# A change to a kernel

A Trainium2 kernel in raw Bass. Each change is traced through the code before it is run; then its result is given, and at the end why.

## The inputs

The reference program's inputs, by name, type and shape:

~~~text
L0_attn_x: float32 [8, 1024, 128]
L0_attn_wq: float32 [128, 128]
L0_attn_wk: float32 [128, 128]
L0_attn_wv: float32 [128, 128]
L0_attn_wgq: float32 [128, 64]
L0_attn_wgk: float32 [128, 64]
L0_attn_wgv: float32 [128, 64]
L0_attn_r_out_w: float32 [64, 128]
L0_attn_gate_local_w: float32 [16, 8]
L0_attn_gate_remote_w: float32 [16, 8]
L0_attn_w_out: float32 [128, 128]
L0_ffn_kernel: bfloat16 [128, 128]
L0_ffn_input_scale: float32 [1]
L0_ffn_kernel_scale: float32 [1]
L0_ffn_bias: bfloat16 [128]
L1_attn_A: float32 [128, 128]
L1_attn_B: float32 [128, 128]
L1_attn_W_in: float32 [128, 128]
L1_attn_b_in: float32 [128]
L1_attn_W_gate: float32 [128, 128]
L1_attn_b_gate: float32 [128]
L1_attn_W_out: float32 [128, 128]
L1_attn_b_out: float32 [128]
L1_ffn_Wr: float32 [128, 8]
L1_ffn_br: float32 [8]
L1_ffn_W1: float32 [8, 128, 512]
L1_ffn_b1: float32 [8, 512]
L1_ffn_W2: float32 [8, 128, 512]
L1_ffn_b2: float32 [8, 512]
L1_ffn_W3: float32 [8, 512, 128]
L1_ffn_b3: float32 [8, 128]
~~~

## The kernel

This version passes the check below. Parts that the changes do not touch are left out, as marked.

~~~python
from contextlib import ExitStack
import concourse.bass as bass
from concourse import mybir
F32 = mybir.dt.float32
BF16 = mybir.dt.bfloat16
F16 = mybir.dt.float16
U32 = mybir.dt.uint32
ALU = mybir.AluOpType
ACT = mybir.ActivationFunctionType
AX = mybir.AxisListType
P = 128
B, S, D = 8, 1024, 128
NJ = S // P
# ... lines 14 to 31 stand in the diff
class Cut:
    def __init__(self, area):
        self.area, self.at = area, 0
    def take(self, n, dt=F32):
        words = n if dt == F32 else (n + 1) // 2
        words += words % 2
        v = self.area[:, self.at:self.at + words]
        self.at += words
        assert self.at <= WORK, self.at
        return v if dt == F32 else v.bitcast(dt)
class Memory:
    pass
class Arrays:
    def __init__(self, aps):
        (self.x, self.wq, self.wk, self.wv, self.wgq, self.wgk, self.wgv, self.r_out_w, self.gate_local_w,
         self.gate_remote_w, self.w_out, self.f_kernel, self.f_sin, self.f_sk, self.f_bias, self.A, self.B,
         self.W_in, self.b_in, self.W_gate, self.b_gate, self.W_out, self.b_out, self.Wr, self.br, self.W1, self.b1,
         self.W2, self.b2, self.W3, self.b3) = aps
def lay_out(nc, ctx):
    def sb(name, shape, dt=F32):
        return ctx.enter_context(nc.sbuf_tensor(name, shape, dt))
    m = Memory()
    m.X = sb("X", [P, NU, D])
# ... lines 55 to 61 left out
    m.Wst = mflat[:, 0:ef]
    m.W3s = mflat[:, ef:2 * ef].rearrange("p (e n) -> p e n", e=E)
    m.stats = sb("stats", [P, NU, 6])
    m.mv = sb("mv", [P, NU, 2])
    m.rstd = sb("rstd", [P, NU])
    m.nhalf = sb("nhalf", [P, NU])
    m.ident = sb("ident", [P, P])
# ... lines 69 to 81 left out
    m.wr = sb("wr", [P, E])
# ... lines 83 to 85 left out
    m.bcol = sb("bcol", [P, 3])
    m.bout = sb("bout", [P, D])
    m.fsc = sb("fsc", [P, 5])
    m.br = sb("br", [P, E])
    m.iota8 = sb("iota8", [P, E])
    m.routp = sb("routp", [LD, D])
    m.w5T = sb("w5T", [P, 6, D])
    m.fk = sb("fk", [P, D], BF16)
    m.fkq = sb("fkq", [P, D], BF16)
    m.fbias = sb("fbias", [P, D], BF16)
    m.b12 = sb("b12", [P, 2, NC4, E])
    m.st4 = sb("st4", [P, B, 6])
    m.mv4 = sb("mv4", [P, B, 2])
    m.tick = sb("tick", [P, 2])
    m.rstd4 = sb("rstd4", [P, B])[:, :]
    m.gkbd = sb("gkbd", [LD, B, LH, NL])
    m.b3bd = m.gkbd[:, 0:2, :, :].rearrange("p b h n -> p (b h n)")
    m.gvx = sb("gvx", [P, B * NC4, 2, 9])
    m.glr = sb("glr", [P, NU, 2 * H])
    m.psum = ctx.enter_context(nc.psum_tensor("psum", [P, 8 * 512], F32))
    m.ps = [m.psum[:, 512 * n:512 * (n + 1)] for n in range(8)]
    return m
def setup(nc, ctx, m, a):
    s_w = ctx.enter_context(nc.semaphore("s_w"))
# ... lines 110 to 112 left out
    m.s_x = [ctx.enter_context(nc.semaphore(f"s_x{j}")) for j in range(NJ)]
# ... lines 114 to 116 left out
    m.b12r = c.take(2 * DFF)[0:E].rearrange("p (n d) -> p n d", n=2)
# ... lines 118 to 120 left out
    def rowb(v):
        return v.rearrange("(o n) -> o n", o=1).broadcast_to([P, v.shape[0]])
    for dst, src in ((m.wq, a.wq), (m.wk, a.wk), (m.wv, a.wv), (m.wgq, a.wgq), (m.wgk, a.wgk), (m.wgv, a.wgv),
                     (m.rout, a.r_out_w), (m.fk, a.f_kernel), (m.wr, a.Wr)):
# ... lines 125 to 144 left out
    with nc.Block() as block:
# ... lines 146 to 151 left out
        def _(act):
            for dst, src in loads:
                act.dma_start(dst, src).then_inc(s_w, 16)
        @block.gpsimd
        def _(e):
            done = [0]
            def step(ins):
                ins.then_inc(s_const, 1)
                done[0] += 1
                e.wait_ge(s_const, done[0])
# ... lines 162 to 180 left out
        def _(e):
            done = [0]
            def step(ins):
                ins.then_inc(s_dve, 1)
                done[0] += 1
                e.wait_ge(s_dve, done[0])
# ... lines 187 to 200 left out
            e.wait_ge(s_w, 16 * len(loads))
# ... lines 202 to 223 left out
        def _(e):
            e.wait_ge(s_const, m.const_ident)
            e.wait_ge(s_w, 16 * len(loads))
# ... lines 227 to 245 left out
MOMENTS = 6
def moments(e, s_step, before, st, mean, ve):
    n = [0]
    def step(ins):
        ins.then_inc(s_step, 1)
        n[0] += 1
        e.wait_ge(s_step, before + n[0])
    m1, q1, m2, q2 = (st[:, :, k] for k in (1, 2, 4, 5))
    step(e.tensor_tensor(mean, m1, m2, ALU.subtract))
    step(e.scalar_tensor_tensor(ve, mean, 0.25, mean, ALU.mult, ALU.mult))
    step(e.tensor_tensor(q1, q1, q2, ALU.add))
    step(e.scalar_tensor_tensor(ve, q1, 1.0 / D, ve, ALU.mult, ALU.add))
    step(e.tensor_tensor(mean, m1, m2, ALU.add))
    e.tensor_scalar(mean, mean, 0.5, None, ALU.mult)
    step(e.tensor_scalar(ve, ve, EPS, None, ALU.add))
    assert n[0] == MOMENTS
def norm_all(nc, ctx, m, a):
    def sem(name):
        return ctx.enter_context(nc.semaphore(name))
    s_st, s_var, s_rs = sem("ln1_stats"), sem("ln1_var"), sem("ln1_rstd")
# ... lines 266 to 271 left out
    with nc.Block() as block:
# ... lines 273 to 319 left out
        def _(e):
            def turn(j, k):
                e.wait_ge(s_xn, j + 1)
                for h in range(2):
                    if not isinstance(j, int) or j >= 2:
                        e.wait_ge(s_cp, 2 * (j - 2) + h + 1)
                    for b in range(HALF):
                        last = e.transpose(m.ps[2 * k + h][:, D * b:D * (b + 1)], xn[k][:, HALF * h + b, :], m.ident[:, :])
                    last.then_inc(s_tr, 1)
# ... lines 329 to 349 left out
def wait(e, semaphore, value):
    if not isinstance(value, int) or value > 0:
        e.wait_ge(semaphore, value)
def skewed(e, front, back, n, peeled=1):
    def body(t):
        front(2 * t + 1, 1)
        back(2 * t, 0)
        front(2 * t + 2, 0)
        back(2 * t + 1, 1)
# ... lines 359 to 366 left out
def local_attention(nc, ctx, m, a):
    def sem(name):
        return ctx.enter_context(nc.semaphore("local_" + name))
    s_xd, s_qkg, s_kt, s_gt, s_qx, s_v, s_vx, s_ones = (sem(n) for n in ("windows", "qkg", "k", "gates", "q", "v", "v_kept", "ones"))
    s_sc, s_sm, s_mx, s_sub, s_exp = (sem(n) for n in ("scores", "masked", "max", "shifted", "exp"))
    s_t, s_ptd, s_pta, s_pv, s_rec, s_o = (sem(n) for n in ("turned", "turned_dve", "turned_act", "pv", "norm", "out"))
# ... lines 373 to 387 left out
    with nc.Block() as block:
# ... lines 389 to 408 left out
        def _(e):
            def turn(i, k):
                e.wait_ge(s_exp, 2 * i + k + 1)
                for r in range(2):
                    if k == 0:
                        wait(e, s_pta if r else s_ptd, 2 * i)
                    else:
                        e.wait_ge(s_pta if r else s_ptd, 2 * i + 1)
                    for b in range(NB):
                        last = e.transpose(bank_t[r][:, P * b:P * b + P],
                                           Pr[:, NB * k + b, 2 * r:2 * r + 2, :].rearrange("p g k -> p (g k)"), m.ident[:, :])
                    last.then_inc(s_t, 1)
# ... lines 421 to 471 left out
        def _(e):
# ... lines 473 to 483 left out
            def front(i, v, var):
# ... lines 485 to 494 left out
                for n in range(4):
                    e.wait_ge(s_sc, 4 * i + n + 1)
                    wait(e, s_exp, 2 * (i - 1))
                    half = slice(2 * (n % 2), 2 * (n % 2) + 2)
# ... lines 499 to 574 left out
def latent_attention(nc, ctx, m, a):
    def sem(name):
        return ctx.enter_context(nc.semaphore("latent_" + name))
    s_gq, s_gqk, s_sc, s_sm, s_mx, s_sub, s_exp = (sem(n) for n in ("q", "q_kept", "scores", "masked", "max", "shifted", "exp"))
    s_t, s_pt, s_pv, s_rec, s_lat, s_t2, s_lt, s_rm, s_gr = (sem(n) for n in ("turned", "turned_kept", "pv", "recip", "normed", "out_turned", "out_kept", "remote", "gated"))
    s_mix, s_t3, s_mt, s_wo, s_x, s_st = (sem(n) for n in ("mixed", "mix_turned", "mix_kept", "projected", "added", "stats"))
# ... lines 581 to 599 left out
    bq, bs, bw, bt, bo, b2, br, b3 = m.ps
    with nc.Block() as block:
        @block.tensor
        def _(e):
# ... lines 604 to 610 left out
            def turn(u, k, j):
                e.wait_ge(s_exp, u + 1)
                wait(e, s_pt, u)
                for n in range(4):
                    last = e.transpose(bt[:, P * n:P * n + P], Pl[k % 2][:, P * n:P * n + P], m.ident[:, :])
                last.then_inc(s_t, 1)
# ... lines 617 to 642 left out
        def _(e):
# ... lines 644 to 659 left out
            def gate(u, k, j):
# ... lines 661 to 665 left out
            def add(u, k, j):
                e.wait_ge(s_wo, u + 1)
                e.tensor_tensor(m.X[:, u, :], m.X[:, u, :], bw[:, 0:D], ALU.add).then_inc(s_x, 1)
            def stat(u, k, j):
                e.wait_ge(s_x, u + 1)
                e.bn_stats(m.stats[:, u, :], m.X[:, u, :]).then_inc(s_st, 1)
# ... lines 672 to 693 left out
        def _(e):
# ... lines 695 to 710 left out
            def keep_mix(u, k, j):
                e.wait_ge(s_t3, u + 1)
                wait(e, s_wo, u - 1)
                e.copy(finT[k % 2], b3[:, 0:P]).then_inc(s_mt, 1)
            pipeline(e, [(0, keep_q), (1, exps), (3, keep_pt), (5, keep_out), (7, keep_mix)], NU, W, 2 * W)
def ffn(nc, ctx, m, a):
    def sem(name):
        return ctx.enter_context(nc.semaphore("ffn_" + name))
    s_mo, s_rs, s_n, s_q, s_t, s_qt, s_y, s_y1, s_y2, s_x, s_st = (
        sem(n) for n in ("moments", "rstd", "normed", "rounded", "turned", "turned_kept", "product", "scaled", "biased", "added", "stats"))
# ... lines 721 to 730 left out
    with nc.Block() as block:
        @block.vector
        def _(e):
            moments(e, s_mo, 0, m.stats[:, :, :], m.mv[:, :, 0], m.mv[:, :, 1])
            e.wait_ge(s_rs, 1)
            per = [0]
            def rounded(i, k, j):
# ... lines 738 to 742 left out
                def step(ins):
                    ins.then_inc(s_n, 1)
                    n[0] += 1
                    e.wait_ge(s_n, FFN_STEPS * i + n[0])
# ... lines 747 to 752 left out
            def stat(i, k, j):
                e.wait_ge(s_x, i + 1)
                for b in range(B):
                    last = e.bn_stats(m.stats[:, B * i + b, :], m.X[:, B * i + b, :])
                last.then_inc(s_st, 1)
            pipeline(e, [(0, rounded), (2, stat)], NJ, 2, 2)
            e.wait_ge(s_st, NJ)
            moments(e, s_mo, MOMENTS, m.stats[:, :, :], m.mv[:, :, 0], m.mv[:, :, 1])
        @block.gpsimd
        def _(e):
            e.wait_ge(s_mo, MOMENTS)
            e.tensor_tensor(m.rstd[:, :], m.mv[:, :, 1], m.nhalf[:, :], ALU.pow).then_inc(s_rs, 1)
            def bias(i, k, j):
                e.wait_ge(s_y1, 2 * i + 2)
                wait(e, s_x, i - 1)
                e.tensor_tensor(y2[k].rearrange("p (b n) -> p b n", b=B), y1[k].rearrange("p (b n) -> p b n", b=B),
                                m.fbias[:, :].rearrange("p (o n) -> p o n", o=1).broadcast_to([P, B, D]), ALU.add).then_inc(s_y2, 1)
                e.wait_ge(s_y2, i + 1)
                x = m.X[:, bass.ds(B * i, B), :]
                e.tensor_tensor(x, x, y2[k].rearrange("p (b n) -> p b n", b=B), ALU.add).then_inc(s_x, 1)
            pipeline(e, [(1, bias)], NJ, 2, 2)
            e.wait_ge(s_mo, 2 * MOMENTS)
            e.tensor_tensor(m.rstd[:, :], m.mv[:, :, 1], m.nhalf[:, :], ALU.pow).then_inc(s_rs, 1)
            e.wait_ge(s_rs, 2)
        @block.tensor
        def _(e):
            def turn(i, k, j):
                e.wait_ge(s_q, i + 1)
                wait(e, s_qt, i - 1)
                for b in range(B):
                    last = e.transpose(m.ps[k][:, :].bitcast(BF16)[:, P * b:P * b + P], qb[k][:, D * b:D * b + D], m.identb[:, :])
                last.then_inc(s_t, 1)
# ... lines 785 to 794 left out
        def _(e):
            def keep(i, k, j):
                e.wait_ge(s_t, i + 1)
                wait(e, s_y, 2 * (i - 1))
                e.copy(qT[k], m.ps[k][:, :].bitcast(BF16)).then_inc(s_qt, 1)
            def scale(i, k, j):
                wait(e, s_y2, i - 1)
                for h in range(2):
                    e.wait_ge(s_y, 2 * i + h + 1)
                    e.activation(y1[k][:, 512 * h:512 * h + 512], m.ps[2 + 2 * k + h][:, :], ACT.Copy, scale=m.fsc[:, 4:5]).then_inc(s_y1, 1)
            pipeline(e, [(0, keep), (1, scale)], NJ, 2, 2)
FFN_STEPS = 10
def split_weights(nc, ctx, m, a):
    s_in = ctx.enter_context(nc.semaphore("experts_loaded"))
    s_w3 = ctx.enter_context(nc.semaphore("experts_down_loaded"))
    s_z = ctx.enter_context(nc.semaphore("b3_zeros"))
    s_hi, s_lo = (ctx.enter_context(nc.semaphore(n)) for n in ("experts_high", "experts_low"))
    st = m.Wst.rearrange("p (e f) -> p e f", e=E)
    with nc.Block() as block:
        @block.sync
        def _(sp):
            sp.dma_start(st, a.W1.rearrange("e d f -> d e f")).then_inc(s_in, 16)
            for c in range(NC4):
                sp.dma_start(m.W3s[:, :, D * c:D * c + D], a.W3[:, P * c:P * c + P, :].rearrange("e p n -> p e n")).then_inc(s_w3, 16)
            sp.wait_ge(s_z, 1)
            for b in range(B):
                sp.dma_start(m.b3bd[E * b:E * (b + 1), D * b:D * (b + 1)], a.b3).then_inc(s_w3, 16)
            sp.wait_ge(s_lo, 1)
            sp.dma_start(st, a.W2.rearrange("e d f -> d e f")).then_inc(s_in, 16)
            sp.wait_ge(s_w3, 16 * (NC4 + B))
        @block.gpsimd
        def _(e):
            e.memset(m.b3bd, 0.0).then_inc(s_z, 1)
        @block.scalar
        def _(e):
            for n, hi in enumerate((m.W1h, m.W2h)):
                e.wait_ge(s_in, 16 * n + 16)
                e.copy(hi, st).then_inc(s_hi, 1)
        @block.vector
        def _(e):
            for n, (hi, lo) in enumerate(((m.W1h, m.W1l), (m.W2h, m.W2l))):
                e.wait_ge(s_hi, n + 1)
                e.tensor_tensor(lo, st, hi, ALU.subtract).then_inc(s_lo, 1)
# ... lines 838 to 866 stand in the diff
    ix = c.take(B * E).bitcast(U32).rearrange("p (b e) -> p b e", b=B)
    ixf = c.take(B * 2).rearrange("p (b e) -> p b e", b=B)
    ws = c.take(B * 2).rearrange("p (b e) -> p b e", b=B)
    eq = [c.take(B * E).rearrange("p (b e) -> p b e", b=B) for _ in range(2)]
    cwp = c.take(P)
    cw = cwp[:, 0:B * E].rearrange("p (b e) -> p b e", b=B)
    cwT = c.take(P)[0:B * E]
# ... lines 874 to 944 stand in the diff
                            e.matmul(bA[ch % 2], m.W1l[:, x, f], xh, start=False, stop=True).then_inc(s_a, 1)
                            wait(e, s_h, two_back(g, ch, fresh))
                            e.matmul(bB[ch % 2], m.W2h[:, x, f], xh, start=True, stop=False)
                            e.matmul(bB[ch % 2], m.W2h[:, x, f], xl, start=False, stop=False)
# ... lines 949 to 1078 stand in the diff
                            e.wait_ge(s_sa, 4 * g_ + ch + 1)
                            wait(e, s_w3, two_back(g_, ch, fresh))
# ... lines 1081 to 1152 stand in the diff
            with e.Fori(0, NJ) as j:
# ... lines 1154 to 1160 stand in the diff
        m = lay_out(nc, ctx)
        m.out = out
        a = Arrays(arrays)
        for stage in stages:
            stage(nc, ctx, m, a)
        if dump:
            dump(nc, ctx, m)
_INS = {"x": "L0_attn_x", "wq": "L0_attn_wq", "wk": "L0_attn_wk", "wv": "L0_attn_wv", "wgq": "L0_attn_wgq",
# ... lines 1169 to 1173 left out
        "Wr": "L1_ffn_Wr", "br": "L1_ffn_br", "W1": "L1_ffn_W1", "b1": "L1_ffn_b1", "W2": "L1_ffn_W2",
# ... lines 1175 to 1190 left out
~~~

## The check

Each version is built for the chip and then run in the instruction-level simulator with its race detector on. The run must end, and the outputs must be finite and agree with the reference within bounds. A version can fail by a data race, a semaphore race, a deadlock, NaN or inf, wrong values, a read of memory that it has not written, or a refusal by the build. The simulator fills memory that was never written with NaN and refuses most reads of bytes that still belong to an earlier tile.

## Change 1, to the kernel above

~~~diff
--- before.py
+++ after.py
@@ -14,18 +14,22 @@
 NU = NJ * B
 H, HD = 16, 8
 HG, HH = 4, 4
+E, DFF = 8, 512
 WIN = 32
 NB = P // WIN
 KW = 2 * WIN
 XW = P + WIN
 LH, LD, NL = 8, 64, 64
 CHUNK = S // NL
-E, DFF = 8, 512
 NC4 = DFF // P
 EPS = 1e-5
 NEG = -1.0e30
 ISQ = float(1.0 / (8.0 ** 0.5))
-STEPS = 8
+STEPS = 7
+FIRST = P - STEPS * 2 * E
+PARTS = 5
+POST_TURN, POST_LOGITS, POST_GAP, POST_SHARES = 5, 9, 12, 14
+KP = 10
 HALF = 4
 N5 = HALF * P
 WORK = 14592
@@ -838,29 +842,33 @@
 def scan_and_experts(nc, ctx, m, a):
     def sem(name):
         return ctx.enter_context(nc.semaphore("x_" + name))
-    s_n3, s_t3, s_x3, s_pi, s_in, s_pg, s_g, s_c, s_u = (sem(n) for n in ("normed", "turned", "xT", "in_proj", "inp", "gate_proj", "gate", "carry", "drive"))
+    s_n3, s_t3, s_x3, s_pi, s_in, s_pg, s_g, s_gl, s_c = (
+        sem(n) for n in ("normed", "turned", "xT", "in_proj", "inp", "gate_proj", "gate_tanh", "gate_links", "carry"))
+    s_gc, s_k2, s_cb, s_u = (sem(n) for n in ("gate_moved", "carry_links", "carry_moved", "drive"))
     s_ch, s_th, s_r = (sem(n) for n in ("step_product", "step_tanh", "step_state"))
-    s_a, s_sa, s_b, s_h, s_w3, s_yd = (sem(n) for n in ("up_a", "silu", "up_b", "hidden", "down", "summed"))
-    s_S, s_po, s_xo, s_st, s_mo, s_rs, s_n4, s_t4, s_x4f, s_x4, s_pr, s_lg, s_d, s_w, s_k, s_cw, s_tc, s_ct, s_pb, s_xb = (
-        sem(n) for n in ("states", "out_proj", "residual", "stats4", "moments4", "rstd4", "normed4", "turned4", "xT4", "parts4", "logits_raw",
+    s_a, s_sa, s_b, s_h, s_w3, s_ys, s_yd = (
+        sem(n) for n in ("up_a", "silu", "up_b", "hidden", "down", "weighed", "summed"))
+    s_bo, s_S, s_po, s_xo, s_mo, s_rs, s_n4, s_t4, s_x4f, s_x4, s_pr, s_d, s_w, s_k, s_cw, s_tc, s_ct, s_pb, s_xb = (
+        sem(n) for n in ("out_biased", "states", "out_proj", "residual", "moments4", "rstd4", "normed4", "turned4", "xT4", "parts4",
                          "logits", "gap", "gap_tanh", "chain", "shares", "shares_turned", "shares_kept", "bias_sum", "biased"))
     s_out, s_z, s_tk = sem("written"), sem("zeroed"), sem("tick_zeroed")
     c = Cut(m.work)
     w = B * P
-    n3 = c.take(w).rearrange("p (b d) -> p b d", b=B)
-    x3T = c.take(w)
-    Sx = x3T.rearrange("p (b t) -> p b t", b=B)
-    inp = c.take(w)
-    inpv = inp.rearrange("p (b t) -> p b t", b=B)
+    n4 = c.take(w).rearrange("p (b d) -> p b d", b=B)
+    Sx = c.take(w).rearrange("p (b t) -> p b t", b=B)
     g = c.take(w)
     gv = g.rearrange("p (b t) -> p b t", b=B)
-    tmp = c.take(w)
+    inpN, gN, CN = [m.Wst[:, n * w:(n + 1) * w] for n in range(3)]
+    n3 = c.take(N5).rearrange("p (b d) -> p b d", b=HALF)
+    x3 = c.take(N5)
+    tmp = c.take(N5)
     Cb = c.take(B * (P + 1)).rearrange("p (b t) -> p b t", b=B)
     R = c.take(B * (P + 1)).rearrange("p (b t) -> p b t", b=B)
     x4f = c.take(w)
     x4h, x4l = c.take(w, F16), c.take(w, F16)
-    sa = [c.take(512) for _ in range(2)]
-    hb = [c.take(512) for _ in range(2)]
+    sa = [c.take(N5) for _ in range(2)]
+    hb = [c.take(N5) for _ in range(2)]
+    yw = c.take(N5)
     th = [c.take(B) for _ in range(2)]
     lg = c.take(B * E).rearrange("p (b e) -> p b e", b=B)
     mx8 = c.take(B * E).rearrange("p (b e) -> p b e", b=B)
@@ -874,71 +882,119 @@
     U = m.psum[:, 0:1024]
     bU, bA, bB, bY, bZ = m.ps[0:2], m.ps[2:4], m.ps[4:6], m.ps[6], m.ps[7]
     AT, BT, WinT, WgT, WoT = (m.w5T[:, n, :] for n in range(5))
-    XR = 2 * MOMENTS
     def rounds(e, round_):
-        round_(0, True, False)
-        with e.Fori(1, NJ) as j:
-            round_(j, True, True)
-        round_(NJ, False, True)
-    def halves(e, j, body, flush):
+        round_(0, True, False, True)
+        with e.Fori(1, NJ - 1) as j:
+            round_(j, True, True, True)
+        round_(NJ - 1, True, True, False)
+        round_(NJ, False, True, False)
+    def halves(e, j, body, flush, ahead):
+        def turn(h, x, fresh, part):
+            body(16 * (j - 1) + 8 * h + x, FIRST + STEPS * (8 * h + x), h, x, fresh, part)
         with e.Fori(0, 2) as h:
-            body(16 * (j - 1) + 8 * h, 16 * j + 8 * h, h, 0, True)
-            with e.Fori(1, E) as x:
-                body(16 * (j - 1) + 8 * h + x, 16 * j + 8 * h + x, h, x, False)
+            written = PARTS if ahead else 1
+            for x in range(written):
+                turn(h, x, x == 0, x if ahead else None)
+            with e.Fori(written, E) as x:
+                turn(h, x, False, None)
             flush(16 * (j - 1) + 8 * h + 7, h)
     def two_back(g, ch, fresh):
         return 4 * g if fresh and ch == 0 else 4 * g + ch - 1
     with nc.Block() as block:
         @block.tensor
         def _(e):
-            def pre(j):
-                wait(e, s_h, 64 * (j - 1))
-                wait(e, s_yd, 16 * (j - 1))
-                e.wait_ge(s_n3, j + 1)
-                for h in range(2):
-                    for b in range(HALF):
-                        last = e.transpose(bA[h][:, P * b:P * b + P], n3[:, HALF * h + b, :], m.ident[:, :])
-                    last.then_inc(s_t3, 1)
-                for h in range(2):
-                    e.wait_ge(s_x3, 2 * j + h + 1)
-                    e.matmul(bB[h], WinT, x3T[:, 512 * h:512 * h + 512], start=True, stop=True).then_inc(s_pi, 1)
-                for h in range(2):
-                    e.wait_ge(s_in, 2 * j + h + 1)
-                    e.matmul(bA[h], WgT, inp[:, 512 * h:512 * h + 512], start=True, stop=True).then_inc(s_pg, 1)
-                for h in range(2):
-                    e.matmul(bU[h], BT, inpv.rearrange("p b t -> p t b")[:, 64 * h:64 * h + 64, :], start=True, stop=True)
-                e.wait_ge(s_c, j + 1)
-                for h in range(2):
-                    last = e.matmul(bU[h], AT, Cb[:, :, 0:P].rearrange("p b t -> p t b")[:, 64 * h:64 * h + 64, :], start=False, stop=True, skip_group_check=True)
-                last.then_inc(s_u, 1)
-            def step(T, t, s):
-                wait(e, s_r, T + s)
-                e.matmul(U[:, bass.ds(B * (t + s), B)], AT, R[:, :, bass.ds(t + s, 1)].rearrange("p b o -> p (b o)"),
+            def turned(q, h):
+                e.wait_ge(s_n3, q + 1)
+                wait(e, s_g, q)
+                for b in range(HALF):
+                    last = e.transpose(bZ[:, P * b:P * b + P], n3[:, b, :], m.ident[:, :])
+                last.then_inc(s_t3, 1)
+            def in_proj(q, h):
+                e.wait_ge(s_x3, q + 1)
+                e.matmul(bZ, WinT, x3, start=True, stop=True).then_inc(s_pi, 1)
+            def gate_proj(q, h):
+                e.wait_ge(s_in, q + 1)
+                e.matmul(bZ, WgT, inpN[:, bass.ds(N5 * h, N5)], start=True, stop=True).then_inc(s_pg, 1)
+            parts = {1: turned, 2: in_proj, 3: gate_proj}
+            def step(j, t):
+                wait(e, s_r, P * j + t)
+                if isinstance(t, int) and t == 0:
+                    e.wait_ge(s_u, j + 1)
+                e.matmul(U[:, bass.ds(B * t, B)], AT, R[:, :, bass.ds(t, 1)].rearrange("p b o -> p (b o)"),
                          start=False, stop=True, skip_group_check=True).then_inc(s_ch, 1)
-            def down(g, x, ch):
+            def start(j, scan, post):
+                if scan:
+                    wait(e, s_th, P * j)
+                    e.wait_ge(s_in, 2 * j + 2)
+                    for h in range(2):
+                        e.matmul(bU[h], BT, inpN.rearrange("p (b t) -> p t b", b=B)[:, 64 * h:64 * h + 64, :], start=True, stop=True)
+                if post:
+                    wait(e, s_h, 64 * (j - 1))
+                    wait(e, s_sa, 64 * (j - 1))
+                    e.wait_ge(s_S, j)
+                    for h in range(2):
+                        for b in range(HALF):
+                            last = e.matmul(bA[h][:, D * b:D * b + D], Sx[:, HALF * h + b, :], WoT, start=True, stop=True)
+                        last.then_inc(s_po, 1)
+                if scan:
+                    e.wait_ge(s_cb, j + 1)
+                    for h in range(2):
+                        last = e.matmul(bU[h], AT, Cb[:, :, 0:P].rearrange("p b t -> p t b")[:, 64 * h:64 * h + 64, :], start=False, stop=True, skip_group_check=True)
+                    last.then_inc(s_u, 1)
+            def turn4(j, h):
+                e.wait_ge(s_n4, 2 * (j - 1) + h + 1)
+                for b in range(HALF):
+                    last = e.transpose(bB[h][:, P * b:P * b + P], n4[:, HALF * h + b, :], m.ident[:, :])
+                last.then_inc(s_t4, 1)
+            def logits(j):
+                e.wait_ge(s_x4f, 2 * j)
+                wait(e, s_g, 2 * j + 2) if not isinstance(j, int) or j < NJ - 1 else e.wait_ge(s_g, 2 * NJ)
+                for b in range(B):
+                    last = e.matmul(bZ[:, E * b:E * b + E], x4f[:, P * b:P * b + P], m.wr[:, :], start=True, stop=True)
+                last.then_inc(s_pr, 1)
+            def turn_shares(j):
+                e.wait_ge(s_cw, j)
+                wait(e, s_ys, 16 * (j - 1))
+                e.transpose(bY[:, 0:P], cwp, m.ident[:, :]).then_inc(s_tc, 1)
+            def bias_sum(j):
+                e.wait_ge(s_ct, j)
+                e.matmul(bY, cwT, m.b3bd[:, 0:N5], start=True, stop=True)
+                e.matmul(bZ, cwT, m.b3bd[:, N5:2 * N5], start=True, stop=True).then_inc(s_pb, 1)
+            def down(g, x, ch, new):
                 e.wait_ge(s_h, 4 * g + ch + 1)
                 if ch == 0:
-                    wait(e, s_yd, g)
-                for n in range(HALF):
-                    last = e.matmul(bY[:, D * n:D * n + D], hb[ch % 2][:, P * n:P * n + P], m.W3s[:, x, D * ch:D * ch + D],
-                                    start=(ch == 0 and n == 0), stop=(ch == NC4 - 1), skip_group_check=True)
+                    if new is not None:
+                        e.wait_ge(s_xb, new)
+                    wait(e, s_ys, g)
+                for b in range(HALF):
+                    last = e.matmul(bY[:, D * b:D * b + D], hb[ch % 2][:, P * b:P * b + P],
+                                    m.W3s[:, bass.ds(x, 1), D * ch:D * ch + D].rearrange("p o n -> p (o n)"),
+                                    start=ch == 0, stop=True, skip_group_check=ch > 0)
                 last.then_inc(s_w3, 1)
-            def round_(j, scan, moe):
-                if scan:
-                    pre(j)
-                def body(g, T, h, x, fresh):
-                    for s in range(STEPS):
-                        if scan:
-                            step(8 * T, 64 * h + 8 * x, s)
+            def round_(j, scan, moe, ahead):
+                start(j, scan, moe)
+                beside = {POST_TURN: lambda: turn4(j, 0), POST_TURN + 1: lambda: turn4(j, 1), POST_LOGITS: lambda: logits(j),
+                          POST_SHARES: lambda: turn_shares(j), FIRST - 1: lambda: bias_sum(j)}
+                for t in range(FIRST):
+                    if scan:
+                        step(j, t)
+                    if moe and t in beside:
+                        beside[t]()
+                def body(g, t, h, x, fresh, part):
+                    for s in range(8):
+                        if scan and s < STEPS:
+                            step(j, t + s)
+                        ch = s // 2
+                        if part in parts and s == 5:
+                            parts[part](2 * (j + 1) + h, h)
                         if not moe:
                             continue
-                        ch = s // 2
                         f = slice(P * ch, P * ch + P)
-                        xh, xl = x4h[:, bass.ds(512 * h, 512)], x4l[:, bass.ds(512 * h, 512)]
+                        xh, xl = x4h[:, bass.ds(N5 * h, N5)], x4l[:, bass.ds(N5 * h, N5)]
                         if s % 2 == 0:
                             if fresh and s == 0:
                                 e.wait_ge(s_x4, j)
-                                e.wait_ge(s_xb, j)
+                                e.wait_ge(s_xo, 2 * j)
                             wait(e, s_sa, two_back(g, ch, fresh))
                             e.matmul(bA[ch % 2], m.W1h[:, x, f], xh, start=True, stop=False)
                             e.matmul(bA[ch % 2], m.W1h[:, x, f], xl, start=False, stop=False)
@@ -949,130 +1005,232 @@
                         else:
                             e.matmul(bB[ch % 2], m.W2l[:, x, f], xh, start=False, stop=True).then_inc(s_b, 1)
                             if ch > 0:
-                                down(g, x, ch - 1)
+                                down(g, x, ch - 1, j if fresh else None)
                             elif not fresh:
-                                down(g - 1, x - 1, NC4 - 1)
+                                down(g - 1, x - 1, NC4 - 1, None)
                 def flush(g, h):
                     if moe:
-                        down(g, E - 1, NC4 - 1)
-                halves(e, j, body, flush)
-                if scan:
-                    post(j)
-            def post(j):
-                wait(e, s_h, 64 * j)
-                wait(e, s_yd, 16 * j)
-                e.wait_ge(s_S, j + 1)
-                for h in range(2):
-                    for b in range(HALF):
-                        last = e.matmul(bA[h][:, D * b:D * b + D], Sx[:, HALF * h + b, :], WoT, start=True, stop=True)
-                    last.then_inc(s_po, 1)
-                e.wait_ge(s_n4, j + 1)
-                for h in range(2):
-                    for b in range(HALF):
-                        last = e.transpose(bB[h][:, P * b:P * b + P], n3[:, HALF * h + b, :], m.ident[:, :])
-                    last.then_inc(s_t4, 1)
-                e.wait_ge(s_x4f, 2 * j + 2)
-                for b in range(B):
-                    last = e.matmul(bZ[:, E * b:E * b + E], x4f[:, P * b:P * b + P], m.wr[:, :], start=True, stop=True)
-                last.then_inc(s_pr, 1)
-                e.wait_ge(s_cw, j + 1)
-                e.transpose(bY[:, 0:P], cwp, m.ident[:, :]).then_inc(s_tc, 1)
-                e.wait_ge(s_ct, j + 1)
-                e.wait_ge(s_xo, 2 * j + 2)
-                for h in range(2):
-                    last = e.matmul(bA[h], cwT, m.b3bd[:, 512 * h:512 * h + 512], start=True, stop=True)
-                last.then_inc(s_pb, 1)
+                        down(g, E - 1, NC4 - 1, None)
+                halves(e, j, body, flush, ahead)
+            for h in range(2):
+                for part in (1, 2, 3):
+                    parts[part](h, h)
             rounds(e, round_)
         @block.scalar
         def _(e):
             e.preload_act_table_set("silu_and_others")
-            def pre(j):
-                for h in range(2):
-                    e.wait_ge(s_t3, 2 * j + h + 1)
-                    if h == 0:
-                        wait(e, s_po, 2 * j)
-                    e.copy(x3T[:, 512 * h:512 * h + 512], bA[h]).then_inc(s_x3, 1)
-                for h in range(2):
-                    e.wait_ge(s_pi, 2 * j + h + 1)
-                    e.activation(inp[:, 512 * h:512 * h + 512], bB[h], ACT.Identity, bias=m.bcol[:, 0:1]).then_inc(s_in, 1)
-                for h in range(2):
-                    e.wait_ge(s_pg, 2 * j + h + 1)
-                    e.activation(g[:, 512 * h:512 * h + 512], bA[h], ACT.Tanh, bias=m.bcol[:, 2:3], scale=0.5).then_inc(s_g, 1)
-            def round_(j, scan, moe):
+            def keep_x(q, h):
+                e.wait_ge(s_t3, q + 1)
+                wait(e, s_pi, q)
+                e.copy(x3, bZ).then_inc(s_x3, 1)
+            def keep_inp(q, h):
+                e.wait_ge(s_pi, q + 1)
+                e.activation(inpN[:, bass.ds(N5 * h, N5)], bZ, ACT.Identity, bias=m.bcol[:, 0:1]).then_inc(s_in, 1)
+            def keep_gate(q, h):
+                e.wait_ge(s_pg, q + 1)
+                e.activation(gN[:, bass.ds(N5 * h, N5)], bZ, ACT.Tanh, bias=m.bcol[:, 2:3], scale=0.5).then_inc(s_g, 1)
+            parts = {1: keep_x, 2: keep_inp, 3: keep_gate}
+            def step(j, t, k):
+                e.wait_ge(s_ch, P * j + t + 1)
+                e.activation(th[k], U[:, bass.ds(B * t, B)], ACT.Tanh).then_inc(s_th, 1)
+            def keep4(j, h):
+                e.wait_ge(s_t4, 2 * (j - 1) + h + 1)
+                wait(e, s_pr, j - 1)
+                e.copy(x4f[:, N5 * h:N5 * h + N5], bB[h]).then_inc(s_x4f, 1)
+            def gap(j):
+                e.wait_ge(s_d, j)
+                e.activation(ws[:, :, 0], ws[:, :, 1], ACT.Tanh, scale=0.5).then_inc(s_w, 1)
+            def keep_shares(j):
+                e.wait_ge(s_tc, j)
+                e.copy(cwT, bY[0:B * E, 0:P]).then_inc(s_ct, 1)
+            def round_(j, scan, moe, ahead):
                 if scan:
-                    pre(j)
-                def body(g_, T, h, x, fresh):
-                    for s in range(STEPS):
-                        if scan:
-                            e.wait_ge(s_ch, 8 * T + s + 1)
-                            e.activation(th[s % 2], U[:, bass.ds(B * (64 * h + 8 * x + s), B)], ACT.Tanh).then_inc(s_th, 1)
+                    e.wait_ge(s_c, 2 * j + 2)
+                    wait(e, s_r, P * j)
+                    e.copy(g, gN).then_inc(s_gc, 1)
+                beside = {POST_TURN + 1: lambda: keep4(j, 0), POST_TURN + 2: lambda: keep4(j, 1), POST_GAP: lambda: gap(j),
+                          POST_SHARES + 1: lambda: keep_shares(j)}
+                for t in range(FIRST):
+                    if scan:
+                        step(j, t, t % 2)
+                    if moe and t in beside:
+                        beside[t]()
+                def body(g_, t, h, x, fresh, part):
+                    for s in range(8):
+                        if scan and s < STEPS:
+                            step(j, t + s, s % 2)
                         if moe and s % 2 == 0:
                             ch = s // 2
                             e.wait_ge(s_a, 4 * g_ + ch + 1)
                             wait(e, s_h, two_back(g_, ch, fresh))
                             e.activation(sa[ch % 2], bA[ch % 2], ACT.Silu, bias=m.b12[:, 0, ch, bass.ds(x, 1)]).then_inc(s_sa, 1)
-                halves(e, j, body, lambda g_, h: None)
-                if scan:
-                    post(j)
-            def post(j):
-                for h in range(2):
-                    e.wait_ge(s_t4, 2 * j + h + 1)
-                    e.copy(x4f[:, 512 * h:512 * h + 512], bB[h]).then_inc(s_x4f, 1)
-                e.wait_ge(s_d, j + 1)
-                e.activation(ws[:, :, 0], ws[:, :, 1], ACT.Tanh, scale=0.5).then_inc(s_w, 1)
-                e.wait_ge(s_tc, j + 1)
-                e.copy(cwT, bY[0:B * E, 0:P]).then_inc(s_ct, 1)
+                        if part in parts and s == 7:
+                            parts[part](2 * (j + 1) + h, h)
+                halves(e, j, body, lambda g_, h: None, ahead)
+            for h in range(2):
+                for part in (1, 2, 3):
+                    parts[part](h, h)
             rounds(e, round_)
         @block.gpsimd
         def _(e):
             e.memset(R[:, :, 0:1], 0.0).then_inc(s_z, 1)
             e.memset(Cb[:, :, 0:1], 0.0).then_inc(s_z, 1)
             e.memset(cwp, 0.0).then_inc(s_z, 1)
-            with e.Fori(0, NJ) as j:
-                e.wait_ge(s_mo, MOMENTS * (j + 1))
-                e.tensor_tensor(m.rstd4, m.mv4[:, :, 1], m.nhalf[:, 0:B], ALU.pow).then_inc(s_rs, 1)
+            def gates(q, h):
+                half = bass.ds(N5 * h, N5)
+                e.wait_ge(s_g, q + 1)
+                e.tensor_scalar(gN[:, half], gN[:, half], 0.5, 0.5, ALU.mult, ALU.add).then_inc(s_gl, 1)
+                e.wait_ge(s_gl, 2 * q + 1)
+                e.tensor_tensor(tmp, gN[:, half], inpN[:, half], ALU.mult).then_inc(s_gl, 1)
+                e.wait_ge(s_gl, 2 * q + 2)
+                e.tensor_tensor(CN[:, half], inpN[:, half], tmp, ALU.subtract).then_inc(s_c, 1)
+            def round_(j, scan, moe, ahead):
+                if moe:
+                    e.wait_ge(s_mo, MOMENTS * j)
+                    e.tensor_tensor(m.rstd4, m.mv4[:, :, 1], m.nhalf[:, 0:B], ALU.pow).then_inc(s_rs, 1)
+                if scan:
+                    e.wait_ge(s_n3, 2 * j + 2)
+                    u8 = m.X[:, bass.ds(B * j, B), :]
+                    e.tensor_tensor(u8, u8, m.bout[:, :].rearrange("p (o n) -> p o n", o=1).broadcast_to([P, B, D]), ALU.add).then_inc(s_bo, 1)
+                def summed(g_, h, x):
+                    e.wait_ge(s_ys, g_ + 1)
+                    e.wait_ge(s_xb, j)
+                    e.wait_ge(s_yd, g_) if not isinstance(g_, int) or g_ > 0 else None
+                    xh = m.X[:, bass.ds(B * (j - 1) + HALF * h, HALF), :]
+                    e.tensor_tensor(xh, xh, yw.rearrange("p (b n) -> p b n", b=HALF), ALU.add).then_inc(s_yd, 1)
+                def body(g_, t, h, x, fresh, part):
+                    if moe and not fresh:
+                        summed(g_ - 1, h, x - 1)
+                    if part == 4:
+                        gates(2 * (j + 1) + h, h)
+                halves(e, j, body, (lambda g_, h: summed(g_, h, E - 1)) if moe else (lambda g_, h: None), ahead)
+            for h in range(2):
+                gates(h, h)
+            rounds(e, round_)
         @block.vector
         def _(e):
             e.wait_ge(s_z, 3)
             e.memset(m.tick[:, :], 0.0).then_inc(s_tk, 1)
             e.wait_ge(s_tk, 1)
-            def pre(j):
-                if isinstance(j, int) and j == 0:
-                    pass
-                else:
-                    wait(e, s_t4, 2 * j)
-                for b in range(B):
-                    u = B * j + b
-                    last = e.tensor_scalar(n3[:, b, :], m.X[:, u, :], m.mv[:, u, 0:1], m.rstd[:, bass.ds(u, 1)], ALU.subtract, ALU.mult)
-                last.then_inc(s_n3, 1)
-                if not isinstance(j, int):
-                    e.tensor_copy(Cb[:, :, 0:1], Cb[:, :, P:P + 1])
-                    e.tensor_copy(R[:, :, 0:1], R[:, :, P:P + 1]).then_inc(s_k, 1)
-                    e.wait_ge(s_k, KP * j)
-                e.wait_ge(s_g, 2 * j + 2)
-                e.tensor_scalar(g, g, 0.5, 0.5, ALU.mult, ALU.add).then_inc(s_k, 1)
-                e.wait_ge(s_k, KP * j + 1)
-                e.tensor_tensor(tmp, g, inp, ALU.mult).then_inc(s_k, 1)
-                e.wait_ge(s_k, KP * j + 2)
-                e.tensor_tensor(Cb[:, :, 1:P + 1], inpv, tmp.rearrange("p (b t) -> p b t", b=B), ALU.subtract).then_inc(s_c, 1)
-            def round_(j, scan, moe):
+            def normed(j, q, h, b):
+                u = B * j + HALF * h + b
+                if b == 0:
+                    wait(e, s_t3, q)
+                last = e.tensor_scalar(n3[:, b, :], m.X[:, u, :], m.mv[:, u, 0:1], m.rstd[:, bass.ds(u, 1)], ALU.subtract, ALU.mult)
+                if b == HALF - 1:
+                    last.then_inc(s_n3, 1)
+            def step(j, t, k):
+                e.wait_ge(s_th, P * j + t + 1)
+                if isinstance(t, int) and t == 0:
+                    e.wait_ge(s_gc, j + 1)
+                e.tensor_tensor(R[:, :, bass.ds(t + 1, 1)].rearrange("p b o -> p (b o)"), th[k],
+                                gv[:, :, bass.ds(t, 1)].rearrange("p b o -> p (b o)"), ALU.mult).then_inc(s_r, 1)
+            def start(j, scan, post):
+                if post:
+                    e.wait_ge(s_r, P * j)
+                    wait(e, s_po, 2 * (j - 1))
+                    wait(e, s_cb, j)
+                    e.tensor_tensor(Sx, R[:, :, 1:P + 1], Cb[:, :, 1:P + 1], ALU.add).then_inc(s_S, 1)
                 if scan:
-                    pre(j)
-                def summed(g_, h, x):
+                    if post:
+                        e.tensor_copy(Cb[:, :, 0:1], Cb[:, :, P:P + 1])
+                        e.tensor_copy(R[:, :, 0:1], R[:, :, P:P + 1]).then_inc(s_k2, 1)
+                        e.wait_ge(s_k2, j)
+                        e.wait_ge(s_S, j)
+                    e.wait_ge(s_c, 2 * j + 2)
+                    e.tensor_copy(Cb[:, :, 1:P + 1], CN.rearrange("p (b t) -> p b t", b=B)).then_inc(s_cb, 1)
+                if post:
+                    e.wait_ge(s_bo, j)
+                    for h in range(2):
+                        e.wait_ge(s_po, 2 * (j - 1) + h + 1)
+                        xh = m.X[:, bass.ds(B * (j - 1) + HALF * h, HALF), :]
+                        e.tensor_tensor(xh, xh, bA[h].rearrange("p (b n) -> p b n", b=HALF), ALU.add).then_inc(s_xo, 1)
+            def ending(j):
+                n = [0]
+                iota = m.iota8[:, :].rearrange("p (o n) -> p o n", o=1).broadcast_to([P, B, E])
+                def link(ins):
+                    ins.then_inc(s_k, 1)
+                    n[0] += 1
+                    e.wait_ge(s_k, KP * (j - 1) + n[0])
+                def tick():
+                    e.tensor_copy(m.tick[:, 1:2], m.tick[:, 0:1])
+                def stat(h):
+                    e.wait_ge(s_xo, 2 * (j - 1) + h + 1)
+                    tick()
+                    for b in range(HALF * h, HALF * h + HALF):
+                        last = e.bn_stats(m.st4[:, b, :], m.X[:, B * (j - 1) + b, :])
+                    if h:
+                        link(last)
+                def norm4(h):
+                    if h == 0:
+                        e.wait_ge(s_rs, j)
+                    for b in range(HALF * h, HALF * h + HALF):
+                        last = e.tensor_scalar(n4[:, b, :], m.X[:, B * (j - 1) + b, :], m.mv4[:, b, 0:1], m.rstd4[:, b:b + 1], ALU.subtract, ALU.mult)
+                    last.then_inc(s_n4, 1)
+                def split_high():
+                    e.wait_ge(s_x4f, 2 * j)
+                    link(e.tensor_copy(x4h, x4f))
+                def split_low():
+                    e.tensor_tensor(x4l, x4f, x4h, ALU.subtract).then_inc(s_x4, 1)
+                def best():
+                    e.wait_ge(s_pr, j)
+                    link(e.tensor_tensor(lg, bZ[:, 0:B * E].rearrange("p (b e) -> p b e", b=B),
+                                         m.br[:, :].rearrange("p (o n) -> p o n", o=1).broadcast_to([P, B, E]), ALU.add))
+                    tick()
+                    for b in range(B):
+                        last = e.max(mx8[:, b, :], lg[:, b, :])
+                    link(last)
+                def which():
+                    e.tensor_tensor(ws[:, :, 1], mx8[:, :, 0], mx8[:, :, 1], ALU.subtract).then_inc(s_d, 1)
+                    for b in range(B):
+                        last = e.max_index(ix[:, b, :], mx8[:, b, :], lg[:, b, :])
+                    link(last)
+                def match():
+                    link(e.tensor_copy(ixf, ix[:, :, 0:2]))
+                    for k in range(2):
+                        last = e.tensor_tensor(eq[k], iota, ixf[:, :, k:k + 1].broadcast_to([P, B, E]), ALU.is_equal)
+                    link(last)
+                def shares():
+                    e.wait_ge(s_w, j)
+                    link(e.tensor_scalar(ws[:, :, 1], ws[:, :, 0], -0.5, 0.5, ALU.mult, ALU.add))
+                    link(e.tensor_scalar(ws[:, :, 0], ws[:, :, 0], 0.5, 0.5, ALU.mult, ALU.add))
+                    for k in range(2):
+                        last = e.tensor_tensor(eq[k], eq[k], ws[:, :, k:k + 1].broadcast_to([P, B, E]), ALU.mult)
+                    link(last)
+                    wait(e, s_tc, j - 1)
+                    e.tensor_tensor(cw, eq[0], eq[1], ALU.add).then_inc(s_cw, 1)
+                    assert n[0] == KP, n[0]
+                return {0: lambda: stat(0), 1: lambda: stat(1),
+                        2: lambda: moments(e, s_mo, MOMENTS * (j - 1), m.st4[:, :, :], m.mv4[:, :, 0], m.mv4[:, :, 1]),
+                        3: lambda: norm4(0), 4: lambda: norm4(1), POST_TURN + 3: split_high, POST_LOGITS: split_low,
+                        POST_LOGITS + 1: best, POST_GAP - 1: which, POST_GAP: match, POST_GAP + 1: shares}
+            def round_(j, scan, moe, ahead):
+                start(j, scan, moe)
+                beside = ending(j) if moe else {}
+                for t in range(FIRST):
+                    if scan:
+                        step(j, t, t % 2)
+                    if t in beside:
+                        beside[t]()
+                if moe:
+                    e.wait_ge(s_pb, j)
+                    for h in range(2):
+                        xh = m.X[:, bass.ds(B * (j - 1) + HALF * h, HALF), :]
+                        last = e.tensor_tensor(xh, xh, (bY, bZ)[h].rearrange("p (b n) -> p b n", b=HALF), ALU.add)
+                    last.then_inc(s_xb, 1)
+                    e.wait_ge(s_cw, j)
+                def weighed(g_, h, x):
                     e.wait_ge(s_w3, 4 * g_ + 4)
-                    for n in range(HALF):
-                        u = B * (j - 1) + HALF * h + n
-                        last = e.scalar_tensor_tensor(m.X[:, u, :], bY[:, D * n:D * n + D],
-                                                      cw[:, HALF * h + n, bass.ds(x, 1)], m.X[:, u, :],
-                                                      ALU.mult, ALU.add)
-                    last.then_inc(s_yd, 1)
-                def body(g_, T, h, x, fresh):
-                    for s in range(STEPS):
-                        if scan:
-                            t = 64 * h + 8 * x + s
-                            e.wait_ge(s_th, 8 * T + s + 1)
-                            e.tensor_tensor(R[:, :, bass.ds(t + 1, 1)].rearrange("p b o -> p (b o)"), th[s % 2],
-                                            gv[:, :, bass.ds(t, 1)].rearrange("p b o -> p (b o)"), ALU.mult).then_inc(s_r, 1)
+                    wait(e, s_yd, g_)
+                    share = cw[:, bass.ds(HALF * h, HALF), bass.ds(x, 1)].broadcast_to([P, HALF, D])
+                    e.tensor_tensor(yw.rearrange("p (b n) -> p b n", b=HALF), bY.rearrange("p (b n) -> p b n", b=HALF), share,
+                                    ALU.mult).then_inc(s_ys, 1)
+                def body(g_, t, h, x, fresh, part):
+                    for s in range(8):
+                        if scan and s < STEPS:
+                            step(j, t + s, s % 2)
+                        if part == 0 and s % 2 == 0:
+                            normed(j + 1, 2 * (j + 1) + h, h, s // 2)
                         if moe and s % 2 == 1:
                             ch = s // 2
                             e.wait_ge(s_b, 4 * g_ + ch + 1)
@@ -1081,72 +1239,11 @@
                             e.scalar_tensor_tensor(hb[ch % 2], bB[ch % 2], m.b12[:, 1, ch, bass.ds(x, 1)], sa[ch % 2],
                                                    ALU.add, ALU.mult).then_inc(s_h, 1)
                         if moe and s == 2 and not fresh:
-                            summed(g_ - 1, h, x - 1)
-                halves(e, j, body, (lambda g_, h: summed(g_, h, E - 1)) if moe else (lambda g_, h: None))
-                if scan:
-                    post(j)
-            def post(j):
-                u8 = m.X[:, bass.ds(B * j, B), :]
-                e.wait_ge(s_r, P * (j + 1))
-                e.tensor_tensor(Sx, R[:, :, 1:P + 1], Cb[:, :, 1:P + 1], ALU.add).then_inc(s_S, 1)
-                for h in range(2):
-                    e.wait_ge(s_po, 2 * j + h + 1)
-                    xh = m.X[:, bass.ds(B * j + HALF * h, HALF), :]
-                    e.tensor_tensor(xh, xh, bA[h].rearrange("p (b n) -> p b n", b=HALF), ALU.add).then_inc(s_xo, 1)
-                e.wait_ge(s_xo, 2 * j + 2)
-                k = [KP * j + 2]
-                def step(ins):
-                    ins.then_inc(s_k, 1)
-                    k[0] += 1
-                    e.wait_ge(s_k, k[0])
-                def tick():
-                    e.tensor_copy(m.tick[:, 1:2], m.tick[:, 0:1])
-                step(e.tensor_tensor(u8, u8, m.bout[:, :].rearrange("p (o n) -> p o n", o=1).broadcast_to([P, B, D]), ALU.add))
-                tick()
-                for b in range(B):
-                    last = e.bn_stats(m.st4[:, b, :], m.X[:, B * j + b, :])
-                step(last)
-                moments(e, s_mo, MOMENTS * j, m.st4[:, :, :], m.mv4[:, :, 0], m.mv4[:, :, 1])
-                e.wait_ge(s_rs, j + 1)
-                e.wait_ge(s_t3, 2 * j + 2)
-                for b in range(B):
-                    last = e.tensor_scalar(n3[:, b, :], m.X[:, B * j + b, :], m.mv4[:, b, 0:1], m.rstd4[:, b:b + 1], ALU.subtract, ALU.mult)
-                last.then_inc(s_n4, 1)
-                e.wait_ge(s_x4f, 2 * j + 2)
-                step(e.tensor_copy(x4h, x4f))
-                e.tensor_tensor(x4l, x4f, x4h, ALU.subtract).then_inc(s_x4, 1)
-                e.wait_ge(s_pr, j + 1)
-                step(e.tensor_tensor(lg, bZ[:, 0:B * E].rearrange("p (b e) -> p b e", b=B),
-                                     m.br[:, :].rearrange("p (o n) -> p o n", o=1).broadcast_to([P, B, E]), ALU.add))
-                tick()
-                for b in range(B):
-                    last = e.max(mx8[:, b, :], lg[:, b, :])
-                step(last)
-                tick()
-                for b in range(B):
-                    last = e.max_index(ix[:, b, :], mx8[:, b, :], lg[:, b, :])
-                step(last)
-                e.tensor_tensor(ws[:, :, 1], mx8[:, :, 0], mx8[:, :, 1], ALU.subtract).then_inc(s_d, 1)
-                step(e.tensor_copy(ixf, ix[:, :, 0:2]))
-                for n in range(2):
-                    last = e.tensor_tensor(eq[n], m.iota8[:, :].rearrange("p (o n) -> p o n", o=1).broadcast_to([P, B, E]),
-                                           ixf[:, :, n:n + 1].broadcast_to([P, B, E]), ALU.is_equal)
-                step(last)
-                e.wait_ge(s_w, j + 1)
-                step(e.tensor_scalar(ws[:, :, 1], ws[:, :, 0], -0.5, 0.5, ALU.mult, ALU.add))
-                step(e.tensor_scalar(ws[:, :, 0], ws[:, :, 0], 0.5, 0.5, ALU.mult, ALU.add))
-                for n in range(2):
-                    last = e.tensor_tensor(eq[n], eq[n], ws[:, :, n:n + 1].broadcast_to([P, B, E]), ALU.mult)
-                step(last)
-                e.tensor_tensor(cw, eq[0], eq[1], ALU.add).then_inc(s_cw, 1)
-                e.wait_ge(s_pb, j + 1)
-                for h in range(2):
-                    xh = m.X[:, bass.ds(B * j + HALF * h, HALF), :]
-                    last = e.tensor_tensor(xh, xh, bA[h].rearrange("p (b n) -> p b n", b=HALF), ALU.add)
-                last.then_inc(s_xb, 1)
-                e.wait_ge(s_xb, j + 1)
-                e.wait_ge(s_cw, j + 1)
-                assert not isinstance(j, int) or k[0] == KP * j + KP - 1
+                            weighed(g_ - 1, h, x - 1)
+                halves(e, j, body, (lambda g_, h: weighed(g_, h, E - 1)) if moe else (lambda g_, h: None), ahead)
+            for h in range(2):
+                for b in range(HALF):
+                    normed(0, h, h, b)
             rounds(e, round_)
         @block.sync
         def _(e):
@@ -1154,7 +1251,6 @@
                 e.wait_ge(s_yd, 16 * (j + 1))
                 e.dma_start(m.out[:, bass.ds(P * j, P), :].rearrange("b p f -> p b f"), m.X[:, bass.ds(B * j, B), :]).then_inc(s_out, 16)
             e.wait_ge(s_out, 16 * NJ)
-KP = 14
 STAGES = (setup, norm_all, local_attention, latent_attention, ffn, split_weights, scan_and_experts)
 def mixer_moe(nc, arrays, out, stages=STAGES, dump=None):
     with ExitStack() as ctx:
~~~

### Trace

**1. The diff, hunk by hunk.**
- Constants: STEPS 8→7, FIRST, PARTS, the POST_* slots, KP 14→10.
- Semaphores: adds s_gl, s_gc, s_k2, s_cb, s_ys, s_bo; drops s_lg, s_st.
- Buffers: n4 added, n3/x3/tmp halved, Sx separate, yw new; inpN, gN, CN placed in `m.Wst`.
- rounds/halves: the last scan round is peeled and the first five experts are unrolled with `part`.
- Tensor: projections of the next chunk go through bZ; out projection, router and bias sum are spread over steps 0 to 15; `down` has new start/stop flags on bY.
- Scalar: matching keeps, plus the g copy.
- GpSimd: gates, the b_out addition, the yw addition into X.
- Vector: normed, start, ending, weighed.
- Sync: unchanged waits on s_yd; the old KP line is removed.

**2. Space and step counts.** FIRST = 128 − 7·2·8 = 16. The body starts at 16 + 7·(8h+x); the last start is 121 and s=6 reaches 127, so each t occurs once. The cuts are 3·1024 + 3·512 + 2·1032 + 1024 + 2·512 + 4·512 + 512 + 16 + 352 + 256 = 11904 words, below 14592. Wst holds 4096 words and 3072 are used. Its last reader, the `lo` subtraction, is in the previous Block.

**3. Link counts.** `ending` links stat(1), split_high, best twice, which, match twice, shares three times: 10 = KP. Base KP·(j−1) gives 0 at j=1 and 70 at j=8. `s_mo` uses MOMENTS·(j−1), and gpsimd waits MOMENTS·j. These agree.

**4. bZ in the prologue and ahead parts.** Do the three uses overlap? q=0: turned after s_n3≥1; in_proj after s_x3≥1, when the copy has read bZ; gate_proj after s_in≥1. q=1: `wait(e, s_g, q)` covers the tanh read. x3 is guarded by s_pi≥q, and n3 by s_t3≥q at b==0. Round j, h=0 uses q=2j+2. Logits wait for s_g 2j+2, the full count of the previous round's parts; at NJ the form 2·NJ is used. The bias read of bZ by Vector precedes normed, whose s_n3 gates `turned`. Vector runs in order, so bZ is separated.

**5. inpN, gN, CN lifetimes.** Can chunk j+1 overwrite chunk j? BT matmuls read inpN at start(j); in_proj for q=2j+2 is later on the tensor queue, where matmuls complete in order, and keep_inp waits for s_pi. gN is copied to g after s_c≥2j+2; Vector's first step needs s_gc≥j+1, and later scalar work depends on that step. CN is copied before s_cb; the tensor engine awaits s_cb≥j+1 in start, before gate_proj, whose tanh gates the next CN write. GpSimd's links are 2q+1 and 2q+2, two increments per q. No overlap remains.

**6. Carries.** At j≥1 Vector does Sx after s_r≥128j and s_cb≥j, the two column copies with s_k2, waits s_k2≥j, and only then overwrites Cb. R's column 0 for step 0 reaches the tensor engine through s_cb, then s_u. At j=0 the memsets are ordered by s_z≥3 on Vector before s_cb. Old g readers finish by the scalar wait s_r≥128j. th parity repeats at 6→0, but step t+1's s_ch needs s_r of step t, so th[0] has been read.

**7. A cycle in the rounds?** Round 1: the tensor engine passes s_th≥128 and s_S≥1, gives s_po, then needs s_cb≥2. Vector gives s_S, then s_cb, and only then waits for s_po. s_bo≥1 comes from gpsimd round 0. norm4 at t=3 needs s_rs, which needs only s_mo≥6. Turns at 5 and 6, copies at 6 and 7, split at 8, logits at 9, best at 10, gap at 12, shares at 13, turn at 14, keep and bias_sum at 15 each follow their producers. No cycle.

**8. X and yw.** b_out goes into chunk j after s_n3≥2j+2. Vector adds the projection after s_bo≥j. The bias sum finishes at s_xb≥j, which gpsimd's `summed` awaits. yw is rewritten only after s_yd≥g, and `summed` awaits s_ys≥g+1. The store waits for s_yd≥16(j+1). Ordered.

**9. bA, bB and bY occupancy.** out_proj into bA waits for s_sa and s_h 64(j−1), and expert work waits for s_xo≥2j. bB's turn4 is released through s_x4. bY: turn_shares waits for s_ys 16(j−1), bias_sum for s_ct, and the first down for s_xb≥j; later ones wait for s_ys≥g. Two engines never meet in bY.

**10. The flags of `down`.** The old line had `start=(ch == 0 and n == 0)`. The new one has `start=ch == 0` inside `for b in range(HALF)`. Are four starts in one bank harmless when three later chunks add to them? The four outputs are `bY[:, D*b:D*b+D]`, 128 fp32 columns each, together exactly one 2 KiB bank. The Trainium skill's PSUM page says a first-flag matmul clears the written bits of the whole bank on the quadrants it touches, not just of its own columns; data stay.

By hand, g=0, x=0:
- ch=0, b=0: all bits cleared; columns 0–127 written, bits set.
- b=1: all cleared, including 0–127; 128–255 set.
- b=2: only 256–383 set.
- b=3: only 384–511 set.
- ch=1, b=0, start=False: bits of 0–127 are clear, so the product overwrites the ch=0 partial sum and sets the bits. b=1 and b=2 do the same. b=3 finds its bits set and adds.
- ch=2, ch=3: all bits are set and everything adds.

So b=0,1,2 of each half hold ch 1+2+3, and b=3 holds all four.

**11. Does anything rescue it?** `stop=True` does not touch the bits. `skip_group_check=ch > 0` only silences the later accumulating writes, and at ch=0 each group is opened and closed in one instruction, so nothing is visibly still open. Between `down` of ch and of ch+1 the tensor engine writes bA, bB, bU and perhaps bZ, never bY, so no bit of bY is set meanwhile. The same happens at a middle trip (g=37) and at the last (g=127), since each ch=0 reopens the bank four times. `weighed` reads bY after s_w3≥4g+4 and multiplies by cw: finite, with a quarter of the hidden dimension missing for six of eight batches.

**12. Other start flags.** The out projection, logits and bias sum write each column once, so their cleared bits hurt nothing. bU opens each bank once over all 512 columns, and AT adds later. Up projections open one whole bank each. Only `down` interleaves accumulating groups in one bank.

**13. Weighing.** Semaphore counts, lifetimes and space close on the printed lines; s_sa and s_w3 waits in the partly hidden Vector lines are unchanged. The lost ch=0 term in bY holds on every schedule, raises no error and yields finite numbers. The forecast is wrong values; the residual doubt is whether the comparison's bounds or the simulator's clearing granularity would let it through.

Verdict before the run: it gives wrong values (chance of passing: 21 in 100).

### Result

The version failed with a data race.

~~~text
RaceCondition: Single-core race (core 0)
WRITE(tick) without proper synchronization with prior op WRITE(tick) which is DVE instruction #1502, but this WRITE is only synchronized with DVE instructions through #1501.
Prior Instruction I-12302 : DVE TensorCopy wait:S[x_residual]>=R[DVE_tmp_12270] out=[dt.float32@tick_set+1:[[2, 128], [1, 1]]] in=[dt.float32@tick_set:[[2, 128], [1, 1]]] 
Current Instruction I-12336 : DVE TensorCopy wait:S[x_residual]>=R[DVE_tmp_12282] out=[dt.float32@tick_set+1:[[2, 128], [1, 1]]] in=[dt.float32@tick_set:[[2, 128], [1, 1]]] 
~~~

## Trying a fix

Both lines of the message name the `TensorCopy` of `tick()`: I-12302 in `stat(0)`, I-12336 in `stat(1)`. Only `step(j, 1)` stands between them, and its `s_th` wait proves, through `s_ch`, only that `step(j, 0)` finished: #1501, one before #1502. The `s_xo` waits count earlier additions. The change split the statistics and put `link(last)` under `if h:`, so `stat(0)` waits for none of its instructions. A completed link after each half is needed; it also keeps the `tick()` that carries each wait. `KP` becomes 11. The other `tick()`, in `best`, follows a link. Step 10 found a separate fault in `down`: four starts per bank erase written bits, dropping ch 0 for three outputs. The first start alone must clear `bY`.

~~~diff
--- before.py
+++ after.py
@@ -30,5 +30,5 @@
 PARTS = 5
 POST_TURN, POST_LOGITS, POST_GAP, POST_SHARES = 5, 9, 12, 14
-KP = 10
+KP = 11
 HALF = 4
 N5 = HALF * P
@@ -970,5 +970,5 @@
                     last = e.matmul(bY[:, D * b:D * b + D], hb[ch % 2][:, P * b:P * b + P],
                                     m.W3s[:, bass.ds(x, 1), D * ch:D * ch + D].rearrange("p o n -> p (o n)"),
-                                    start=ch == 0, stop=True, skip_group_check=ch > 0)
+                                    start=(ch == 0 and b == 0), stop=True, skip_group_check=True)
                 last.then_inc(s_w3, 1)
             def round_(j, scan, moe, ahead):
@@ -1160,6 +1160,5 @@
                     for b in range(HALF * h, HALF * h + HALF):
                         last = e.bn_stats(m.st4[:, b, :], m.X[:, B * (j - 1) + b, :])
-                    if h:
-                        link(last)
+                    link(last)
                 def norm4(h):
                     if h == 0:
~~~

The link in `stat(0)` waits for its last `bn_stats`, which comes after the first tick, so the second write is ordered. Eleven links per chunk match `KP = 11`, and only Vector counts `s_k`, so no cycle arises. In `down`, outputs 1 to 3 find clear bits at ch 0, overwrite, and then accumulate, as in the passing kernel. The remaining risk is a later race that the early stop hid. Chance of passing: 80 in 100.

The patched version passed the check.

The run confirms that both fixes together pass; neither ran alone, and nothing ran on a chip. The new link orders the reported pair by making Vector wait for `stat(0)` before `step(j, 1)`. For those two harmless writes it only quiets the check; the hunk in `down` is the one that changes values. A separate scratch column would also do, so "A completed link after each half is needed" is too strong. "Only `step(j, 1)` stands between them" is false: four `bn_stats` do too.

## Why change 1 failed

The rule comes from the message: two DVE writes of the same bytes need a synchronisation that covers the first, and queue order does not count. In the earlier kernel `tick()` was always followed by a `step(last)` with its wait before the next tick.

Only the checker objects. Both writes copy the same zero from column 0, and no printed line reads column 1, so either order leaves the same bytes.

The trace in hindsight. No step visited `m.tick`. Step 3 counted `ending`'s links but passed over `tick()` in `stat(h)` and the missing link at h=0. Step 13 then declared "Semaphore counts, lifetimes and space close", assuming that Vector's scratch writes were ordered. Writing out t=0 and t=1 and asking what each wait covers would have shown it.

The finding of steps 10 and 11 stands by the Trainium skill's PSUM page. The patched version does not have that fault: it restores `start=(ch == 0 and b == 0)`. No run showed wrong values from it. The ranking failed: in round 1 the ticks fall at t=0 and t=1, before the first `down`, so the race is met first.

The sums recount correctly for the failing version: 11904 words, KP = 10, last g = 127.

To carry over. When a linked chain on one engine is split into pieces placed among other steps, list every write of shared scratch, dummy targets included, and find a wait that covers the previous write of those bytes.
